# A change to a kernel

A Trainium2 kernel in raw Bass for eight cores. Each change is traced through the code before it is run; then its result is given, and at the end why.

## The inputs

The reference program's inputs, by name, type and shape, before any split over the cores:

~~~text
dense_ctx: float32 [2048, 16]
ids: int32 [2048, 32]
tbl_0: float32 [12500, 256]
tbl_1: float32 [1000, 256]
tbl_2: float32 [1250, 256]
tbl_3: float32 [12500, 256]
tbl_4: float32 [1250, 256]
tbl_5: float32 [1250, 256]
tbl_6: float32 [1000, 256]
tbl_7: float32 [12500, 256]
tbl_8: float32 [12500, 256]
tbl_9: float32 [1250, 256]
tbl_10: float32 [1250, 256]
tbl_11: float32 [1250, 256]
tbl_12: float32 [1250, 256]
tbl_13: float32 [1250, 256]
tbl_14: float32 [1250, 256]
tbl_15: float32 [1250, 256]
tbl_16: float32 [1250, 256]
tbl_17: float32 [12500, 256]
tbl_18: float32 [1000, 256]
tbl_19: float32 [1250, 256]
tbl_20: float32 [12500, 256]
tbl_21: float32 [12500, 256]
tbl_22: float32 [1250, 256]
tbl_23: float32 [1000, 256]
tbl_24: float32 [1000, 256]
tbl_25: float32 [1000, 256]
tbl_26: float32 [1250, 256]
tbl_27: float32 [1250, 256]
tbl_28: float32 [1000, 256]
tbl_29: float32 [1250, 256]
tbl_30: float32 [1250, 256]
tbl_31: float32 [1000, 256]
W_top1: float32 [512, 512]
b_top1: float32 [512]
W_top2: float32 [512, 256]
b_top2: float32 [256]
W_top3: float32 [256, 1]
~~~

## The kernel

This version passes the check below. Parts that the changes do not touch are left out, as marked.

~~~python
from contextlib import ExitStack
import concourse.bass as bass
from concourse import mybir
P = 128
F32 = mybir.dt.float32
F32R = mybir.dt.float32r
I32 = mybir.dt.int32
U32 = mybir.dt.uint32
ALU = mybir.AluOpType
ACT = mybir.ActivationFunctionType
CORES = 8
N_FEAT = 32
DEPTH = 256
HALVES = DEPTH // P
N_DENSE = 16
TILES = 2
ROWS = TILES * P
LOOKED = (1, 6, 18, 23, 24, 25)
N_LOOK = len(LOOKED)
GATHERED = tuple(f for f in range(N_FEAT) if f not in LOOKED)
F = len(GATHERED)
SLOTS = GATHERED + LOOKED
ROW_TILES = 8
CHUNKS = 2 * N_LOOK
CHUNK_TILES = ROW_TILES // 2
GATHERS = ROWS * F // P
UNITS = GATHERS // 2
UNIT = 2 * P
LAST_UNIT = UNITS - 1
SPLIT_FROM = 1
SPLIT_CHUNK = 2 * SPLIT_FROM
PART_RING = 3
assert UNITS * UNIT == ROWS * F
X_RING = 28
PACE = 320
PACE_LAST, LAST_GATHERS = 80, 4
ONEHOT_RING = 4
STAGE_RING = 8
QUAD = P // N_FEAT
Q = P // QUAD
QUADS = TILES * Q
GROUP = 4
TILE_GROUPS = Q // GROUP
K_TILES = 4
B = 8
BLOCKS = ((8, 0), (16, 0), (24, 0), (24, 16))
SQUARES = (8, 24)
EARLY_BLOCKS, LATE_BLOCKS = (1, 2), (0, 3)
T_COLUMNS = (slice(16, 24), slice(24, 32), slice(0, 16))
T_PIECES = len(T_COLUMNS)
WARM_FIRST, WARM_IDS, WARM_LAST = 16, 8, 8
FIRST_CHUNKS = 3
LOOK_AT = {0: tuple(range(FIRST_CHUNKS)), **{step: (FIRST_CHUNKS + step - 1,) for step in range(1, CHUNKS - FIRST_CHUNKS + 1)}}
DOTS_FROM = CHUNKS - FIRST_CHUNKS
ONEHOTS_AHEAD = 2
QUADS_A_STEP = 5
def copied_at(step):
    if step < DOTS_FROM:
        return (step - 1,) if step > 0 else ()
    return (step - 1, step) if step == DOTS_FROM else (step,)
def quads_until(step):
    if step < DOTS_FROM:
        return 0
    whole = UNIT * min(step, UNITS) // F // QUAD
    return whole if step >= UNITS else min(whole, QUADS_A_STEP * (step - DOTS_FROM + 1))
HALF_QUADS = (UNIT * LAST_UNIT + P) // F // QUAD
assert QUADS - GROUP < HALF_QUADS < QUADS
GROUP_STARTS = (*range(0, QUADS, GROUP), HALF_QUADS, QUADS)
GROUPS = len(GROUP_STARTS) - 1
GROUPS_UNTIL_TILE = (TILE_GROUPS, GROUPS)
PAIR = 2 * N_FEAT
PAIRED_FROM = 13
def group_of(q):
    g = max(g for g in range(GROUPS) if GROUP_STARTS[g] <= q)
    return g, q - GROUP_STARTS[g], GROUP_STARTS[g + 1] - GROUP_STARTS[g]
def groups_until(step):
    return sum(end <= quads_until(step) for end in GROUP_STARTS[1:])
FIRST_DONE = next(step for step in range(UNITS) if quads_until(step) >= Q)
STAGES = (None, None, "turn", "layer1a", "layer1b", "layer2", "layer3")
FIRST_TILE_AT = {FIRST_DONE + k: what for k, what in enumerate(STAGES)}
LAYER1_PARTS = {"layer1a": (0, 1), "layer1b": (2, 3)}
def by_dve(u):
    if u <= DOTS_FROM:
        return u % 2 == 0
    if FIRST_DONE < u <= FIRST_DONE + 2:
        return False
    return u % 2 == 0 and u != LAST_UNIT
def copied_by_dve(u):
    return sum(by_dve(v) or v == LAST_UNIT for v in range(u))
def copied_by_act(u):
    return sum(not by_dve(v) for v in range(u))
def unit_spans(u, at=0, end=UNIT):
    spans = []
    while at < end:
        row, slot = divmod(UNIT * u + at, F)
        left = end - at
        if slot or left < F:
            piece = (at, row, 1, slot, min(F - slot, left))
        else:
            piece = (at, row, left // F, 0, F)
        spans.append(piece)
        at += piece[2] * piece[4]
    return spans
def row_places():
    return [(q // Q, Q * j + q % Q) for q in range(QUADS) for j in range(QUAD)]
def operand_rows():
    def row(a, b):
        i, m = sorted((SLOTS[a], SLOTS[b]))
        return i * (2 * N_FEAT - i - 1) // 2 + (m - i - 1)
    n_pairs = N_FEAT * (N_FEAT - 1) // 2
    rows = []
# ... lines 112 to 122 left out
def build(nc, ids, ids_looked, joined, tables, dense, w1, b1, w2, b2, w3, y):
    H1, H2 = w1.shape[2], w2.shape[2]
    M1, M2 = H1 // P, H2 // P
    TABLE_P = tables[0].shape[0]
    TABLE_SPLIT = TABLE_P // 16 * 16
    with ExitStack() as ctx:
        def sb(name, shape, dt=F32):
            return ctx.enter_context(nc.sbuf_tensor(name, shape, dt))
        def ps(name, shape):
            return ctx.enter_context(nc.psum_tensor(name, shape, F32))
        def sem(name):
            return ctx.enter_context(nc.semaphore(name))
        ids_sb = sb("ids_sb", [P, 2, GATHERS], I32)
        rows_sb = sb("rows_sb", [P, GATHERS], U32)
        X = sb("X", [P, X_RING, DEPTH])
        pace = sb("pace", [P, PACE])
        XT = sb("XT", [P, HALVES, ROWS, N_FEAT])
        ids_row = XT[0:1, 0, 0:N_LOOK * ROWS // N_FEAT, :].bitcast(I32).rearrange("p b f -> p (b f)").rearrange("p (n r) -> p n r", n=N_LOOK)
        ids_f32 = sb("ids_f32", [1, N_LOOK, ROWS], F32R)
        ones = sb("ones", [1, P], F32R)
        ones_f32 = sb("ones_f32", [1, P])
        row_of = sb("row_of", [P, ROW_TILES])
        stage = [sb(f"stage{k}", [P, CHUNK_TILES, DEPTH]) for k in range(STAGE_RING)]
        def chunk_of(q):
            return stage[q % STAGE_RING][0:TABLE_P, :, :]
        onehot = [sb(f"onehot{k}", [P, CHUNK_TILES, ROWS], F32R) for k in range(ONEHOT_RING)]
        part_hi = [sb(f"part_hi{k}", [P, CHUNK_TILES, DEPTH], F32R) for k in range(PART_RING)]
        part_lo = [sb(f"part_lo{k}", [P, CHUNK_TILES, DEPTH], F32R) for k in range(PART_RING)]
        Z = sb("Z", [P, N_FEAT, Q])
        T = sb("T", [P, 2, N_FEAT, N_FEAT // 2])
        TT = sb("TT", [P, K_TILES, P])
        h1 = sb("h1", [P, M1, P])
# ... lines 155 to 162 left out
        ident = sb("ident", [P, P])
        below = sb("below", [P, B, B])
        xt_ps = [ps(f"xt_ps{k}", [P, HALVES, UNIT]) for k in range(2)]
        dots_ps = [ps(f"dots_ps{k}", [P, GROUP, P]) for k in range(2)]
        def turned_rows(u, h):
            return xt_ps[u % 2][:, h, :]
        def last_rows(e, h):
            if e == 0:
                return xt_ps[LAST_UNIT % 2][:, h, 0:P]
            return (xt_ps[1 - LAST_UNIT % 2][:, 0, 0:P], banks[0][:, 0, :])[h]
        banks = [ps(f"bank{k}", [P, 4, P]) for k in range(4)]
        look_ps = [[banks[h][:, 2 * k:2 * k + 2, :].rearrange("p a b -> p (a b)") for h in range(HALVES)] for k in range(2)]
        PAIR_TILES = CHUNK_TILES // 2
# ... lines 176 to 179 left out
        TURNED_AT = {EARLY_BLOCKS[0]: (0, 0), EARLY_BLOCKS[1]: (1, 0), LATE_BLOCKS[0]: (2, 0), LATE_BLOCKS[1]: (2, 1)}
        H2_BANK = (0, 1)
        Y_BANK = 2
        WARM_BANK, WARM_BANK_EARLY = 3, 1
        ids_ps = [dots_ps[n // 2 % 2][:, 2 * (n % 2):2 * (n % 2) + 2, :].rearrange("p a b -> p (a b)") for n in range(N_LOOK)]
        ID_PAIRS = (N_LOOK + 1) // 2
        ids_landed = sem("ids_landed")
        ids_row_landed = sem("ids_row_landed")
        ids_f32_ready = sem("ids_f32_ready")
        ones_ready = sem("ones_ready")
        ids_spread = sem("ids_spread")
        chunk_landed = [sem(f"chunk_landed{q}") for q in range(CHUNKS)]
        dense_landed = sem("dense_landed")
        w1_landed = sem("w1_landed")
        w2_landed = sem("w2_landed")
        small_landed = sem("small_landed")
        gathered = [sem(f"gathered{g}") for g in range(GATHERS)]
        paced = sem("paced")
        rows_ready = sem("rows_ready")
        row_of_ready = sem("row_of_ready")
        onehot_ready = sem("onehot_ready")
        looked_up = sem("looked_up")
        hi_ready = sem("hi_ready")
        x_staged = sem("x_staged")
        lo_ready = sem("lo_ready")
        looked_stored = sem("looked_stored")
        ident_zeroed = sem("ident_zeroed")
        ident_ready = sem("ident_ready")
        below_ready = sem("below_ready")
        turned = sem("turned")
# ... lines 210 to 231 left out
        def _(sp):
            def load_chunk(q):
                n, c = divmod(q, 2)
                if q >= STAGE_RING:
                    freed = q - STAGE_RING
                    if freed < SPLIT_CHUNK:
                        sp.wait_ge(looked_up, HALVES * (freed + 1))
                    else:
                        sp.wait_ge(x_staged, 2 * (freed - SPLIT_CHUNK + 1))
                for rows in (slice(0, TABLE_SPLIT), slice(TABLE_SPLIT, TABLE_P)):
                    sp.dma_start(stage[q % STAGE_RING][rows, :, :],
                                 tables[n][rows, CHUNK_TILES * c:CHUNK_TILES * (c + 1), :]).then_inc(chunk_landed[q], 16)
            sp.dma_start(ids_sb[:, :, :], ids).then_inc(ids_landed, 16)
            sp.dma_start(ids_row[:, :, :], ids_looked).then_inc(ids_row_landed, 16)
            for q in range(CHUNKS):
                load_chunk(q)
            sp.dma_start(dense_sb[:, :, :], dense).then_inc(dense_landed, 16)
            sp.dma_start(w1_sb[:, :, :], w1).then_inc(w1_landed, 16)
            sp.dma_start(w2_sb[:, :, :], w2).then_inc(w2_landed, 16)
            sp.dma_start(b1_sb[:, :], b1).then_inc(small_landed, 16)
            sp.dma_start(b2_sb[:, :], b2).then_inc(small_landed, 16)
            sp.dma_start(w3_sb[:, :], w3).then_inc(small_landed, 16)
            sp.wait_ge(y_ready, TILES)
            sp.dma_start(y, y_sb[:, :, :].rearrange("o t b -> o (t b)")).then_inc(y_stored, 16)
            sp.wait_ge(y_stored, 16)
        @block.gpsimd
        def _(pool):
            pool.iota(row_of[:, :], pattern=[[1, ROW_TILES]], base=0, channel_multiplier=ROW_TILES,
                      allow_small_or_imprecise_dtypes=True).then_inc(row_of_ready, 1)
            pool.memset(ones_f32[:, :], 1.0).then_inc(ones_ready, 1)
            pool.memset(ident[:, :], 0.0).then_inc(ident_zeroed, 1)
            pool.wait_ge(ident_zeroed, 1)
            pool.affine_select(out=ident[:, :], in_=ident[:, :], compare_op=ALU.not_equal, fill=1.0,
                               base=0, pattern=[[-1, P]], channel_multiplier=1).then_inc(ident_ready, 1)
            pool.memset(below[:, :, :], 1.0).then_inc(below_ready, 1)
            pool.wait_ge(below_ready, 1)
            pool.affine_select(out=below[:, :, :], in_=below[:, :, :], compare_op=ALU.is_gt, fill=0.0, base=0,
                               pattern=[[1, B], [-1, B]], channel_multiplier=0).then_inc(below_ready, 1)
            pool.wait_ge(rows_ready, 1)
            for g in range(GATHERS):
                if g > 0:
                    if g >= X_RING and g % 2 == 0:
                        pool.wait_ge(turned, (g - X_RING) // 2 + 1)
                    length = PACE_LAST if g >= GATHERS - LAST_GATHERS else PACE
                    pool.memset(pace[:, 0:length], 0.0).then_inc(paced, 1)
                    pool.wait_ge(paced, g)
                pool.indirect_dma_start(
                    X[:, g % X_RING, :], None, joined, bass.IndirectOffsetOnAxis(rows_sb[:, g:g + 1], 0)
                ).then_inc(gathered[g], 16)
        @block.tensor
        def _(pe):
            def wait_copied(u):
                if copied_by_dve(u):
                    pe.wait_ge(xt_by_dve, copied_by_dve(u))
                if copied_by_act(u):
                    pe.wait_ge(xt_by_act, copied_by_act(u))
            def turn_unit(u):
                if u >= 2:
                    wait_copied(u - 1)
                for e in range(2):
                    g = 2 * u + e
                    pe.wait_ge(gathered[g], 16)
                    for h in range(HALVES):
                        last = pe.transpose(turned_rows(u, h)[:, e * P:(e + 1) * P], X[:, g % X_RING, h * P:(h + 1) * P],
                                            ident[:, :])
                last.then_inc(turned, 1)
            def turn_half(e):
                if e == 0:
                    wait_copied(LAST_UNIT - 1)
                else:
                    wait_copied(LAST_UNIT)
                    pe.wait_ge(y_ready, 1)
                g = 2 * LAST_UNIT + e
                pe.wait_ge(gathered[g], 16)
                for h in range(HALVES):
                    last = pe.transpose(last_rows(e, h), X[:, g % X_RING, h * P:(h + 1) * P], ident[:, :])
                last.then_inc(turned, 1)
            def keep_warm(turns, bank):
                for _ in range(turns):
                    pe.transpose(banks[bank][:, 0, :], ident[:, :], ident[:, :])
            def spread_ids(pair):
                if pair >= 2:
                    pe.wait_ge(onehot_ready, 4 * (pair - 1))
                tables_left = min(2, N_LOOK - 2 * pair)
                pe.matmul(dots_ps[pair % 2][:, 0:2 * tables_left, :].rearrange("p a b -> p (a b)"), ones[:, :],
                          ids_f32[:, 2 * pair:2 * pair + tables_left, :].rearrange("p n b -> p (n b)"),
                          start=True, stop=True).then_inc(ids_spread, 1)
            def look_up(q):
                n, c = divmod(q, 2)
                pe.wait_ge(chunk_landed[q], 32)
                pe.wait_ge(onehot_ready, q + 1)
                if n < SPLIT_FROM:
                    for h in range(HALVES):
                        if c == 0 and n > 0:
                            pe.wait_ge(looked_stored, HALVES * (n - 1) + h + 1)
                        for r in range(CHUNK_TILES):
                            last = pe.matmul(look_ps[n % 2][h], chunk_of(q)[:, r, h * P:(h + 1) * P],
                                             onehot[q % ONEHOT_RING][0:TABLE_P, r, :].bitcast(F32),
                                             start=(c == 0 and r == 0), stop=(c == 1 and r == CHUNK_TILES - 1))
                        last.then_inc(looked_up, 1)
                    return
                at = q - SPLIT_CHUNK
                for part, ready, count in ((part_hi, hi_ready, at + 1), (part_lo, lo_ready, 2 * at + 2)):
                    pe.wait_ge(ready, count)
                    for h in range(HALVES):
                        if c == 0 and part is part_hi:
                            pe.wait_ge(looked_stored, HALVES * (n - 1) + h + 1)
                        for r in range(CHUNK_TILES):
                            last = pe.matmul(look_ps[n % 2][h], part[q % PART_RING][0:TABLE_P, r, h * P:(h + 1) * P],
                                             onehot[q % ONEHOT_RING][0:TABLE_P, r, :],
                                             start=(c == 0 and part is part_hi and r == 0),
                                             stop=(c == 1 and part is part_lo and r == CHUNK_TILES - 1))
                        if part is part_lo:
                            last.then_inc(looked_up, 1)
            def dots(first, end):
                for q in range(first, end):
                    g, place, size = group_of(q)
                    if q == 0:
                        pe.wait_ge(looked_stored, HALVES * N_LOOK)
                    if g >= 2 and place == 0:
                        pe.wait_ge(z_by_dve, g - 1)
                        pe.wait_ge(z_by_act, g - 1)
                    for h in range(HALVES):
                        if g >= PAIRED_FROM:
                            for p in range(QUAD // 2):
                                rows = XT[:, h, QUAD * q + 2 * p:QUAD * q + 2 * (p + 1), :].rearrange("p b f -> p (b f)")
                                last = pe.matmul(dots_ps[g % 2][PAIR * p:PAIR * (p + 1), place, 0:PAIR], rows, rows,
                                                 start=(h == 0), stop=(h == HALVES - 1))
                            continue
                        rows = XT[:, h, QUAD * q:QUAD * (q + 1), :].rearrange("p b f -> p (b f)")
                        last = pe.matmul(dots_ps[g % 2][:, place, :], rows, rows,
                                         start=(h == 0), stop=(h == HALVES - 1))
                    if place == size - 1:
                        last.then_inc(dots_done, 1)
            def turn_c(t, blocks):
                if t > 0:
                    pe.wait_ge(y_ready, t)
                for k in blocks:
                    bank, place = TURNED_AT[k]
                    m0, i0 = BLOCKS[k]
                    if k in EARLY_BLOCKS:
                        pe.wait_ge(z_turned, T_PIECES * t + EARLY_BLOCKS.index(k) + 1)
                    else:
                        pe.wait_ge(t_ready, t + 1)
                    pe.transpose(turn_banks[t][bank][:, place, :], T[:, i0 // (2 * B), m0:m0 + B, :].rearrange("p m i -> p (m i)"),
                                 ident[:, :]).then_inc(c_turned, 1)
            def layer1(t, m, blocks):
                for k in blocks:
                    if k in EARLY_BLOCKS:
                        pe.wait_ge(tt_by_act, len(EARLY_BLOCKS) * t + EARLY_BLOCKS.index(k) + 1)
                    else:
                        pe.wait_ge(tt_by_dve, t + 1)
                    last = pe.matmul(banks[m][:, m, :], w1_sb[:, k, m * P:(m + 1) * P], TT[:, k, :],
                                     start=(k == EARLY_BLOCKS[0]), stop=(k == LATE_BLOCKS[-1]))
                if LATE_BLOCKS[-1] in blocks:
                    last.then_inc(h1_summed, 1)
            def layer2(t):
                for k in range(M1):
                    if k == 0:
                        pe.wait_ge(h1_by_dve, M1 // 2 * t + 1)
                    pe.wait_ge((h1_by_act, h1_by_dve)[k % 2], M1 // 2 * t + k // 2 + 1)
                    for m in range(M2):
                        last = pe.matmul(banks[H2_BANK[m]][:, m, :], w2_sb[:, k, m * P:(m + 1) * P], h1[:, k, :],
                                         start=(k == 0), stop=(k == M1 - 1))
                        if k == M1 - 1:
                            last.then_inc(h2_summed, 1)
            def layer3(t):
                for k in range(M2):
                    pe.wait_ge((h2_by_act, h2_by_dve)[k], t + 1)
                    last = pe.matmul(banks[Y_BANK][0:1, 3, :], w3_sb[:, k:k + 1], h2[:, k, :],
                                     start=(k == 0), stop=(k == M2 - 1))
                last.then_inc(y_summed, 1)
            pe.wait_ge(ident_ready, 1)
            keep_warm(WARM_FIRST, WARM_BANK_EARLY)
            for pair in range(2):
                pe.wait_ge(ids_f32_ready, pair + 2)
                spread_ids(pair)
            keep_warm(WARM_IDS, WARM_BANK_EARLY)
            for step in range(UNITS):
                for q in LOOK_AT.get(step, ()):
                    look_up(q)
                    if q % 4 == 3 and q // 4 + 2 < ID_PAIRS:
                        spread_ids(q // 4 + 2)
                if step != LAST_UNIT:
                    turn_unit(step)
                else:
                    turn_half(0)
                if quads_until(step) > quads_until(step - 1):
                    wait_copied(step)
                    dots(quads_until(step - 1), quads_until(step))
                what = FIRST_TILE_AT.get(step)
                if what == "turn":
                    turn_c(0, EARLY_BLOCKS + LATE_BLOCKS)
                if what == "layer1a":
# ... lines 426 to 432 left out
                if what == "layer3":
                    layer3(0)
            pe.wait_ge(xt_by_dve, copied_by_dve(LAST_UNIT) + 1)
            dots(quads_until(UNITS - 1), HALF_QUADS)
            turn_half(1)
            pe.wait_ge(xt_by_dve, copied_by_dve(LAST_UNIT) + 2)
            pe.wait_ge(xt_by_act, copied_by_act(UNITS))
            dots(HALF_QUADS, QUADS)
            keep_warm(WARM_LAST, WARM_BANK)
# ... lines 442 to 451 left out
        def copy_turned(engine_copy, u):
            for at, row, rows, slot, slots in unit_spans(u):
                done = engine_copy(XT[:, :, row:row + rows, slot:slot + slots],
                                   xt_ps[u % 2][:, :, at:at + rows * slots].rearrange("p h (b f) -> p h b f", f=slots))
            return done
        def copy_last_turned(engine_copy, e, h):
            for at, row, rows, slot, slots in unit_spans(LAST_UNIT, e * P, (e + 1) * P):
                done = engine_copy(XT[:, h, row:row + rows, slot:slot + slots],
                                   last_rows(e, h)[:, at - e * P:at - e * P + rows * slots].rearrange("p (b f) -> p b f", f=slots))
            return done
        def copy_dots(engine_copy, g, samples):
            first, size = GROUP_STARTS[g] % Q, GROUP_STARTS[g + 1] - GROUP_STARTS[g]
            for j in samples:
                lanes = slice(N_FEAT * j, N_FEAT * (j + 1))
                at = N_FEAT * (j % 2) if g >= PAIRED_FROM else N_FEAT * j
                done = engine_copy(Z[lanes, :, first:first + size].rearrange("p m q -> p q m"),
                                   dots_ps[g % 2][lanes, 0:size, at:at + N_FEAT])
            return done
        @block.vector
        def _(dve):
            def make_onehot(q):
                n, c = divmod(q, 2)
                if c == 0:
                    dve.wait_ge(ids_spread, n // 2 + 1)
                if q >= ONEHOT_RING:
                    dve.wait_ge(looked_up, HALVES * (q - ONEHOT_RING + 1))
                rows = row_of[0:TABLE_P, CHUNK_TILES * c:CHUNK_TILES * (c + 1)].rearrange("p (r o) -> p r o", o=1)
                each = ids_ps[n][0:TABLE_P, :].rearrange("p (o b) -> p o b", o=1)
                shape = [TABLE_P, CHUNK_TILES, ROWS]
                dve.tensor_tensor(onehot[q % ONEHOT_RING][0:TABLE_P, :, :], each.broadcast_to(shape), rows.broadcast_to(shape),
                                  ALU.is_equal).then_inc(onehot_ready, 1)
            def make_lo(q):
                at = q - SPLIT_CHUNK
                if at >= PART_RING:
                    dve.wait_ge(looked_up, HALVES * (q - PART_RING + 1))
                dve.wait_ge(hi_ready, at + 1)
                for b in range(2):
                    tiles = slice(PAIR_TILES * b, PAIR_TILES * (b + 1))
                    dve.wait_ge(x_staged, 2 * at + b + 1)
                    dve.tensor_tensor(part_lo[q % PART_RING][0:TABLE_P, tiles, :], x_ps[b][0:TABLE_P],
                                      part_hi[q % PART_RING][0:TABLE_P, tiles, :].bitcast(F32),
                                      ALU.subtract).then_inc(lo_ready, 1)
            def group_dots(g):
                dve.wait_ge(dots_done, g + 1)
                copy_dots(dve.tensor_copy, g, range(0, QUAD // 2)).then_inc(z_by_dve, 1)
            def turn_z(t):
                dve.wait_ge(z_by_dve, GROUPS_UNTIL_TILE[t])
                dve.wait_ge(z_by_act, GROUPS_UNTIL_TILE[t])
                if t > 0:
                    dve.wait_ge(c_turned, K_TILES * t)
                for columns in T_COLUMNS:
                    dve.transpose(T[:, :, columns, :].rearrange("p c m i -> p m c i"), Z[:, columns, :]).then_inc(z_turned, 1)
                if t == 0:
                    dve.wait_ge(below_ready, 2)
                    dve.wait_ge(dense_landed, 16)
                dve.wait_ge(z_turned, T_PIECES * (t + 1))
                def square(m):
                    return T[:, m // (2 * B), m:m + B, m % (2 * B):m % (2 * B) + B]
                for m in SQUARES:
                    done = dve.copy_predicated(square(m), below[:, :, :].bitcast(U32), square(m - B))
                done.then_inc(squares_set, 1)
                dve.wait_ge(squares_set, t + 1)
                for s, m in enumerate(SQUARES):
                    half = T[:, m // (2 * B), :, :].rearrange("p m i -> p (m i)")
                    at = m * 2 * B + m % (2 * B)
                    diagonal = half[:, at:at + (B - 1) * (2 * B + 1) + 1:2 * B + 1]
                    done = dve.tensor_copy(diagonal, dense_sb[:, t, B * s:B * s + B])
                done.then_inc(t_ready, 1)
            def operand(t):
                dve.wait_ge(c_turned, K_TILES * (t + 1))
                dve.tensor_copy(TT[:, 0:K_TILES:3, :], turn_banks[t][2][:, 0:2, :]).then_inc(tt_by_dve, 1)
            def relu1(t, m):
                dve.wait_ge(h1_summed, M1 * t + m + 1)
                dve.tensor_scalar(h1[:, m, :], banks[m][:, m, :], b1_sb[:, m:m + 1], 0.0,
                                  ALU.add, ALU.max).then_inc(h1_by_dve, 1)
            def relu2(t):
                m = 1
                dve.wait_ge(h2_summed, M2 * t + m + 1)
                dve.tensor_scalar(h2[:, m, :], banks[H2_BANK[m]][:, m, :], b2_sb[:, m:m + 1], 0.0,
                                  ALU.add, ALU.max).then_inc(h2_by_dve, 1)
            dve.wait_ge(ids_landed, 16)
            dve.tensor_tensor(rows_sb[:, :], ids_sb[:, 0, :], ids_sb[:, 1, :], ALU.add).then_inc(rows_ready, 1)
            dve.wait_ge(row_of_ready, 1)
            for q in range(ONEHOT_RING):
                make_onehot(q)
            for step in range(UNITS):
                for q in LOOK_AT.get(step, ()):
                    if ONEHOT_RING <= q + ONEHOTS_AHEAD < CHUNKS:
                        make_onehot(q + ONEHOTS_AHEAD)
                    if q >= SPLIT_CHUNK:
                        make_lo(q)
                for u in copied_at(step):
                    if by_dve(u):
                        dve.wait_ge(turned, u + 1)
                        copy_turned(dve.tensor_copy, u).then_inc(xt_by_dve, 1)
                if step == LAST_UNIT:
                    dve.wait_ge(turned, UNITS)
                    for h in range(HALVES):
                        done = copy_last_turned(dve.tensor_copy, 0, h)
                    done.then_inc(xt_by_dve, 1)
                for g in range(groups_until(step - 1), groups_until(step)):
                    group_dots(g)
                    if g == TILE_GROUPS - 1:
                        turn_z(0)
                what = FIRST_TILE_AT.get(step)
                if what == "turn":
                    operand(0)
                if what == "layer1a":
# ... lines 560 to 563 left out
                if what == "layer2":
                    relu2(0)
            dve.wait_ge(turned, UNITS + 1)
            copy_last_turned(dve.tensor_copy, 1, 0).then_inc(xt_by_dve, 1)
            for g in range(groups_until(UNITS - 1), GROUPS):
# ... lines 569 to 575 left out
        def _(act):
            def copy(dst, src):
                return act.activation(dst, src, ACT.Copy)
            def make_hi(q):
                at = q - SPLIT_CHUNK
                act.wait_ge(chunk_landed[q], 32)
                if at >= PART_RING:
                    act.wait_ge(looked_up, HALVES * (q - PART_RING + 1))
                copy(part_hi[q % PART_RING][0:TABLE_P], chunk_of(q)).then_inc(hi_ready, 1)
                for b in range(2):
                    if at > 0:
                        act.wait_ge(lo_ready, 2 * (at - 1) + b + 1)
                    copy(x_ps[b][0:TABLE_P], chunk_of(q)[:, PAIR_TILES * b:PAIR_TILES * (b + 1), :]).then_inc(x_staged, 1)
            def store_looked(n):
                for h in range(HALVES):
                    act.wait_ge(looked_up, HALVES * (2 * n + 1) + h + 1)
                    copy(XT[:, h, :, F + n], look_ps[n % 2][h]).then_inc(looked_stored, 1)
            def group_dots(g):
                act.wait_ge(dots_done, g + 1)
                if g == TILE_GROUPS:
                    act.wait_ge(z_turned, T_PIECES)
                copy_dots(copy, g, range(QUAD // 2, QUAD)).then_inc(z_by_act, 1)
            def operand(t):
                for e, k in enumerate(EARLY_BLOCKS):
                    act.wait_ge(c_turned, K_TILES * t + e + 1)
                    copy(TT[:, k, :], turn_banks[t][e][:, 0, :]).then_inc(tt_by_act, 1)
            def relu1(t, m):
                act.wait_ge(h1_summed, M1 * t + m + 1)
                act.activation(h1[:, m, :], banks[m][:, m, :], ACT.Relu,
                               bias=b1_sb[:, m:m + 1]).then_inc(h1_by_act, 1)
            def relu2(t):
                m = 0
                act.wait_ge(h2_summed, M2 * t + m + 1)
                act.activation(h2[:, m, :], banks[H2_BANK[m]][:, m, :], ACT.Relu,
                               bias=b2_sb[:, m:m + 1]).then_inc(h2_by_act, 1)
            def out(t):
                act.wait_ge(y_summed, t + 1)
                copy(y_sb[:, t, :], banks[Y_BANK][0:1, 3, :]).then_inc(y_ready, 1)
            act.wait_ge(ones_ready, 1)
            copy(ones[:, :], ones_f32[:, :]).then_inc(ids_f32_ready, 1)
            act.wait_ge(ids_row_landed, 16)
            for tables_of in (slice(0, 2), slice(2, N_LOOK)):
                copy(ids_f32[:, tables_of, :], ids_row[:, tables_of, :]).then_inc(ids_f32_ready, 1)
            for step in range(UNITS):
                for q in LOOK_AT.get(step, ()):
                    if q >= SPLIT_CHUNK:
# ... lines 622 to 624 left out
                for u in copied_at(step):
                    if u == DOTS_FROM:
                        store_looked(N_LOOK - 1)
                    if u != LAST_UNIT and not by_dve(u):
                        act.wait_ge(turned, u + 1)
                        copy_turned(copy, u).then_inc(xt_by_act, 1)
                for g in range(groups_until(step - 1), groups_until(step)):
                    group_dots(g)
                what = FIRST_TILE_AT.get(step)
                if what == "turn":
                    operand(0)
                if what == "layer1a":
                    act.wait_ge(small_landed, 48)
                for m in LAYER1_PARTS.get(what, ()):
                    if m % 2 == 0:
# ... lines 640 to 642 left out
                if what == "layer3":
                    out(0)
            act.wait_ge(turned, UNITS + 1)
            copy_last_turned(copy, 1, 1).then_inc(xt_by_act, 1)
            for g in range(groups_until(UNITS - 1), GROUPS):
                group_dots(g)
# ... lines 649 to 653 left out
def kernel(**inputs):
# ... lines 655 to 659 left out
    def given(name, parts):
        parts = [np.ascontiguousarray(a) for a in parts]
        for arrays, a in zip(per_core, parts):
            arrays[name] = a
        return nc.dram_tensor(name, parts[0].shape, mybir.dt.from_np(parts[0].dtype), kind="ExternalInput").ap()
    def same(name, a):
        return given(name, [np.ascontiguousarray(a)] * CORES)
    joined = [np.asarray(inputs[f"tbl_{f}"]) for f in GATHERED]
    before = np.cumsum([0] + [t.shape[0] for t in joined[:-1]]).astype(np.int32)
    def pairs(a):
        return a.reshape(GATHERS, P).T
    ids_in = np.asarray(inputs["ids"])
    assert ids_in.shape[0] == CORES * ROWS
    ids = ids_in[:, list(GATHERED)].reshape(CORES, ROWS, F)
    before = pairs(np.broadcast_to(before, (ROWS, F)))
    ids = given("ids", [np.stack([pairs(ids[c]), before], axis=1) for c in range(CORES)])
    ids_looked = given("ids_looked", list(ids_in[:, list(LOOKED)].reshape(CORES, ROWS, N_LOOK).transpose(0, 2, 1)[:, None]))
    joined = same("joined", np.concatenate(joined, axis=0))
    tables = [np.asarray(inputs[f"tbl_{f}"]) for f in LOOKED]
    tables = [same(f"tbl_{f}", t.reshape(-1, ROW_TILES, DEPTH)) for f, t in zip(LOOKED, tables)]
    tile, lane = np.array(row_places()).T
    dense_in = np.asarray(inputs["dense_ctx"]).reshape(CORES, ROWS, N_DENSE)
    dense = np.empty((CORES, P, TILES, N_DENSE), dense_in.dtype)
    dense[:, lane, tile] = dense_in
    dense = given("dense_ctx", list(dense))
    def by_partition(w):
        return w.reshape(-1, P, w.shape[1]).transpose(1, 0, 2)
# ... lines 687 to 691 left out
    y = nc.dram_tensor("y", (1, ROWS), F32, kind="ExternalOutput").ap()
# ... lines 693 to 697 left out
~~~

## The check

Each version is built for the chip and then run in the instruction-level simulator with its race detector on. The run must end, and the outputs must be finite and agree with the reference within bounds. A version can fail by a data race, a semaphore race, a deadlock, NaN or inf, wrong values, a read of memory that it has not written, or a refusal by the build. The simulator fills memory that was never written with NaN and refuses most reads of bytes that still belong to an earlier tile.

## Change 1, to the kernel above

~~~diff
--- before.py
+++ after.py
@@ -15,27 +15,45 @@
 N_DENSE = 16
 TILES = 2
 ROWS = TILES * P
-LOOKED = (1, 6, 18, 23, 24, 25)
-N_LOOK = len(LOOKED)
-GATHERED = tuple(f for f in range(N_FEAT) if f not in LOOKED)
-F = len(GATHERED)
-SLOTS = GATHERED + LOOKED
+LOOKED = (1, 6, 18, 23, 24)
+SWING = (25, 28, 31)
+N_LOOK, N_SWING = len(LOOKED), len(SWING)
+GATHERED = tuple(f for f in range(N_FEAT) if f not in LOOKED + SWING)
+SLOTS = GATHERED + SWING + LOOKED
+F_OF_TILE = (len(GATHERED) + N_SWING, len(GATHERED))
+LOOK_SLOT = F_OF_TILE[0]
+SWING_SLOT = F_OF_TILE[1]
 ROW_TILES = 8
 CHUNKS = 2 * N_LOOK
+ALL_CHUNKS = CHUNKS + 2 * N_SWING
 CHUNK_TILES = ROW_TILES // 2
-GATHERS = ROWS * F // P
-UNITS = GATHERS // 2
+GATHERS = sum(F_OF_TILE)
 UNIT = 2 * P
+UNITS = (GATHERS + 1) // 2
 LAST_UNIT = UNITS - 1
+FIRST_TILE_END = P * F_OF_TILE[0]
 SPLIT_FROM = 1
 SPLIT_CHUNK = 2 * SPLIT_FROM
 PART_RING = 3
-assert UNITS * UNIT == ROWS * F
-X_RING = 28
+STAGE_RING = 7
+assert GATHERS % 2 == 1 and FIRST_TILE_END % UNIT == P
+def unit_start(u):
+    return 0 if u == 0 else P + UNIT * (u - 1)
+def unit_size(u):
+    return P if u == 0 else UNIT
+def unit_gathers(u):
+    return (0,) if u == 0 else (2 * u - 1, 2 * u)
+def unit_of(g):
+    return (g + 1) // 2
+def place_of(at):
+    if at < FIRST_TILE_END:
+        f = F_OF_TILE[0]
+        return at // f, at % f, f
+    f, at = F_OF_TILE[1], at - FIRST_TILE_END
+    return P + at // f, at % f, f
+X_RING = 24
 PACE = 320
-PACE_LAST, LAST_GATHERS = 80, 4
 ONEHOT_RING = 4
-STAGE_RING = 8
 QUAD = P // N_FEAT
 Q = P // QUAD
 QUADS = TILES * Q
@@ -48,12 +66,18 @@
 EARLY_BLOCKS, LATE_BLOCKS = (1, 2), (0, 3)
 T_COLUMNS = (slice(16, 24), slice(24, 32), slice(0, 16))
 T_PIECES = len(T_COLUMNS)
-WARM_FIRST, WARM_IDS, WARM_LAST = 16, 8, 8
+WARM_FIRST, WARM_IDS, WARM_LAST = 20, 14, 8
 FIRST_CHUNKS = 3
 LOOK_AT = {0: tuple(range(FIRST_CHUNKS)), **{step: (FIRST_CHUNKS + step - 1,) for step in range(1, CHUNKS - FIRST_CHUNKS + 1)}}
 DOTS_FROM = CHUNKS - FIRST_CHUNKS
 ONEHOTS_AHEAD = 2
 QUADS_A_STEP = 5
+SWING_FROM = DOTS_FROM + 1
+SWING_AT = {SWING_FROM + k: CHUNKS + k for k in range(2 * N_SWING)}
+SWING_SUM_AT = {SWING_FROM + 2 * n + 2: n for n in range(N_SWING)}
+SWING_STORE_AT = {SWING_FROM + 2 * n + 3: n for n in range(N_SWING)}
+SECOND_TILE_FROM = SWING_FROM + 2 * N_SWING + 1
+SWING_ONEHOT_FROM = 2
 def copied_at(step):
     if step < DOTS_FROM:
         return (step - 1,) if step > 0 else ()
@@ -61,15 +85,20 @@
 def quads_until(step):
     if step < DOTS_FROM:
         return 0
-    whole = UNIT * min(step, UNITS) // F // QUAD
-    return whole if step >= UNITS else min(whole, QUADS_A_STEP * (step - DOTS_FROM + 1))
-HALF_QUADS = (UNIT * LAST_UNIT + P) // F // QUAD
+    if step >= UNITS:
+        return QUADS
+    row, _, _ = place_of(unit_start(step) + unit_size(step))
+    whole = row // QUAD
+    if step < SECOND_TILE_FROM:
+        whole = min(whole, Q)
+    return min(whole, QUADS_A_STEP * (step - DOTS_FROM + 1))
+HALF_QUADS = place_of(unit_start(LAST_UNIT) + P)[0] // QUAD
 assert QUADS - GROUP < HALF_QUADS < QUADS
 GROUP_STARTS = (*range(0, QUADS, GROUP), HALF_QUADS, QUADS)
 GROUPS = len(GROUP_STARTS) - 1
 GROUPS_UNTIL_TILE = (TILE_GROUPS, GROUPS)
 PAIR = 2 * N_FEAT
-PAIRED_FROM = 13
+PAIRED_FROM = GROUPS - 2
 def group_of(q):
     g = max(g for g in range(GROUPS) if GROUP_STARTS[g] <= q)
     return g, q - GROUP_STARTS[g], GROUP_STARTS[g + 1] - GROUP_STARTS[g]
@@ -89,15 +118,16 @@
     return sum(by_dve(v) or v == LAST_UNIT for v in range(u))
 def copied_by_act(u):
     return sum(not by_dve(v) for v in range(u))
-def unit_spans(u, at=0, end=UNIT):
+def unit_spans(u, at=0, end=None):
+    end = unit_size(u) if end is None else end
     spans = []
     while at < end:
-        row, slot = divmod(UNIT * u + at, F)
+        row, slot, f = place_of(unit_start(u) + at)
         left = end - at
-        if slot or left < F:
-            piece = (at, row, 1, slot, min(F - slot, left))
+        if slot or left < f:
+            piece = (at, row, 1, slot, min(f - slot, left))
         else:
-            piece = (at, row, left // F, 0, F)
+            piece = (at, row, left // f, 0, f)
         spans.append(piece)
         at += piece[2] * piece[4]
     return spans
@@ -137,8 +167,9 @@
         X = sb("X", [P, X_RING, DEPTH])
         pace = sb("pace", [P, PACE])
         XT = sb("XT", [P, HALVES, ROWS, N_FEAT])
-        ids_row = XT[0:1, 0, 0:N_LOOK * ROWS // N_FEAT, :].bitcast(I32).rearrange("p b f -> p (b f)").rearrange("p (n r) -> p n r", n=N_LOOK)
-        ids_f32 = sb("ids_f32", [1, N_LOOK, ROWS], F32R)
+        IDS = N_LOOK * ROWS + N_SWING * P
+        ids_row = XT[0:1, 0, 0:IDS // N_FEAT, :].bitcast(I32).rearrange("p b f -> p (b f)")
+        ids_f32 = sb("ids_f32", [1, IDS], F32R)
         ones = sb("ones", [1, P], F32R)
         ones_f32 = sb("ones_f32", [1, P])
         row_of = sb("row_of", [P, ROW_TILES])
@@ -146,8 +177,11 @@
         def chunk_of(q):
             return stage[q % STAGE_RING][0:TABLE_P, :, :]
         onehot = [sb(f"onehot{k}", [P, CHUNK_TILES, ROWS], F32R) for k in range(ONEHOT_RING)]
-        part_hi = [sb(f"part_hi{k}", [P, CHUNK_TILES, DEPTH], F32R) for k in range(PART_RING)]
-        part_lo = [sb(f"part_lo{k}", [P, CHUNK_TILES, DEPTH], F32R) for k in range(PART_RING)]
+        swing_onehot = [sb(f"swing_onehot{k}", [P, CHUNK_TILES, P], F32R) for k in range(2 * N_SWING)]
+        parts = [sb(f"parts{k}", [P, CHUNK_TILES, 2, DEPTH], F32R) for k in range(PART_RING)]
+        part_hi = [part[:, :, 0, :] for part in parts]
+        part_lo = [part[:, :, 1, :] for part in parts]
+        swing_rows = [sb(f"swing_rows{k}", [P, DEPTH]) for k in range(2)]
         Z = sb("Z", [P, N_FEAT, Q])
         T = sb("T", [P, 2, N_FEAT, N_FEAT // 2])
         TT = sb("TT", [P, K_TILES, P])
@@ -181,14 +215,21 @@
         H2_BANK = (0, 1)
         Y_BANK = 2
         WARM_BANK, WARM_BANK_EARLY = 3, 1
-        ids_ps = [dots_ps[n // 2 % 2][:, 2 * (n % 2):2 * (n % 2) + 2, :].rearrange("p a b -> p (a b)") for n in range(N_LOOK)]
-        ID_PAIRS = (N_LOOK + 1) // 2
+        def ids_at(bank, first, count):
+            return dots_ps[bank][:, :, :].rearrange("p a b -> p (a b)")[:, first:first + count]
+        ids_ps = [ids_at(n // 2 % 2, ROWS * (n % 2), ROWS) for n in range(N_LOOK)]
+        swing_ids_ps = [ids_at(0, ROWS, P), ids_at(0, ROWS + P, P), ids_at(1, 0, P)]
+        SWING_IDS_SPREAD = (3, 3, 4)
+        IDS_A_SPREAD = 2 * ROWS
+        SPREADS = (IDS + IDS_A_SPREAD - 1) // IDS_A_SPREAD
+        def swing_sums(n):
+            return banks[n % 2][:, :, :].rearrange("p a b -> p (a b)")
         ids_landed = sem("ids_landed")
         ids_row_landed = sem("ids_row_landed")
         ids_f32_ready = sem("ids_f32_ready")
         ones_ready = sem("ones_ready")
         ids_spread = sem("ids_spread")
-        chunk_landed = [sem(f"chunk_landed{q}") for q in range(CHUNKS)]
+        chunk_landed = [sem(f"chunk_landed{q}") for q in range(ALL_CHUNKS)]
         dense_landed = sem("dense_landed")
         w1_landed = sem("w1_landed")
         w2_landed = sem("w2_landed")
@@ -203,6 +244,10 @@
         x_staged = sem("x_staged")
         lo_ready = sem("lo_ready")
         looked_stored = sem("looked_stored")
+        swing_onehot_ready = sem("swing_onehot_ready")
+        swing_summed = sem("swing_summed")
+        swing_turned = sem("swing_turned")
+        swing_stored = sem("swing_stored")
         ident_zeroed = sem("ident_zeroed")
         ident_ready = sem("ident_ready")
         below_ready = sem("below_ready")
@@ -242,8 +287,8 @@
                     sp.dma_start(stage[q % STAGE_RING][rows, :, :],
                                  tables[n][rows, CHUNK_TILES * c:CHUNK_TILES * (c + 1), :]).then_inc(chunk_landed[q], 16)
             sp.dma_start(ids_sb[:, :, :], ids).then_inc(ids_landed, 16)
-            sp.dma_start(ids_row[:, :, :], ids_looked).then_inc(ids_row_landed, 16)
-            for q in range(CHUNKS):
+            sp.dma_start(ids_row[:, :], ids_looked).then_inc(ids_row_landed, 16)
+            for q in range(ALL_CHUNKS):
                 load_chunk(q)
             sp.dma_start(dense_sb[:, :, :], dense).then_inc(dense_landed, 16)
             sp.dma_start(w1_sb[:, :, :], w1).then_inc(w1_landed, 16)
@@ -270,10 +315,9 @@
             pool.wait_ge(rows_ready, 1)
             for g in range(GATHERS):
                 if g > 0:
-                    if g >= X_RING and g % 2 == 0:
-                        pool.wait_ge(turned, (g - X_RING) // 2 + 1)
-                    length = PACE_LAST if g >= GATHERS - LAST_GATHERS else PACE
-                    pool.memset(pace[:, 0:length], 0.0).then_inc(paced, 1)
+                    if g >= X_RING:
+                        pool.wait_ge(turned, unit_of(g - X_RING) + 1)
+                    pool.memset(pace[:, :], 0.0).then_inc(paced, 1)
                     pool.wait_ge(paced, g)
                 pool.indirect_dma_start(
                     X[:, g % X_RING, :], None, joined, bass.IndirectOffsetOnAxis(rows_sb[:, g:g + 1], 0)
@@ -288,8 +332,7 @@
             def turn_unit(u):
                 if u >= 2:
                     wait_copied(u - 1)
-                for e in range(2):
-                    g = 2 * u + e
+                for e, g in enumerate(unit_gathers(u)):
                     pe.wait_ge(gathered[g], 16)
                     for h in range(HALVES):
                         last = pe.transpose(turned_rows(u, h)[:, e * P:(e + 1) * P], X[:, g % X_RING, h * P:(h + 1) * P],
@@ -301,7 +344,7 @@
                 else:
                     wait_copied(LAST_UNIT)
                     pe.wait_ge(y_ready, 1)
-                g = 2 * LAST_UNIT + e
+                g = unit_gathers(LAST_UNIT)[e]
                 pe.wait_ge(gathered[g], 16)
                 for h in range(HALVES):
                     last = pe.transpose(last_rows(e, h), X[:, g % X_RING, h * P:(h + 1) * P], ident[:, :])
@@ -309,12 +352,11 @@
             def keep_warm(turns, bank):
                 for _ in range(turns):
                     pe.transpose(banks[bank][:, 0, :], ident[:, :], ident[:, :])
-            def spread_ids(pair):
-                if pair >= 2:
-                    pe.wait_ge(onehot_ready, 4 * (pair - 1))
-                tables_left = min(2, N_LOOK - 2 * pair)
-                pe.matmul(dots_ps[pair % 2][:, 0:2 * tables_left, :].rearrange("p a b -> p (a b)"), ones[:, :],
-                          ids_f32[:, 2 * pair:2 * pair + tables_left, :].rearrange("p n b -> p (n b)"),
+            def spread_ids(k):
+                if k >= 2:
+                    pe.wait_ge(onehot_ready, 4 * (k - 1))
+                count = min(IDS_A_SPREAD, IDS - IDS_A_SPREAD * k)
+                pe.matmul(ids_at(k % 2, 0, count), ones[:, :], ids_f32[:, IDS_A_SPREAD * k:IDS_A_SPREAD * k + count],
                           start=True, stop=True).then_inc(ids_spread, 1)
             def look_up(q):
                 n, c = divmod(q, 2)
@@ -343,10 +385,29 @@
                                              stop=(c == 1 and part is part_lo and r == CHUNK_TILES - 1))
                         if part is part_lo:
                             last.then_inc(looked_up, 1)
+            def look_up_swing(q):
+                n, c = divmod(q - CHUNKS, 2)
+                pe.wait_ge(hi_ready, q - SPLIT_CHUNK + 1)
+                pe.wait_ge(lo_ready, 2 * (q - SPLIT_CHUNK) + 2)
+                if c == 0 and n >= 2:
+                    pe.wait_ge(swing_stored, n - 1)
+                for r in range(CHUNK_TILES):
+                    last = pe.matmul(swing_sums(n), swing_onehot[q - CHUNKS][0:TABLE_P, r, :],
+                                     parts[q % PART_RING][0:TABLE_P, r, :, :].rearrange("p k d -> p (k d)"),
+                                     start=(c == 0 and r == 0), stop=(c == 1 and r == CHUNK_TILES - 1))
+                last.then_inc(looked_up, HALVES)
+            def turn_swing(n):
+                pe.wait_ge(swing_summed, n + 1)
+                for h in range(HALVES):
+                    last = pe.transpose(banks[n % 2][:, h, :], swing_rows[n % 2][:, h * P:(h + 1) * P], ident[:, :])
+                last.then_inc(swing_turned, 1)
             def dots(first, end):
                 for q in range(first, end):
                     g, place, size = group_of(q)
+                    if q == Q:
+                        pe.wait_ge(swing_stored, N_SWING)
                     if q == 0:
+                        pe.wait_ge(swing_onehot_ready, 2 * N_SWING)
                         pe.wait_ge(looked_stored, HALVES * N_LOOK)
                     if g >= 2 and place == 0:
                         pe.wait_ge(z_by_dve, g - 1)
@@ -403,14 +464,14 @@
                 last.then_inc(y_summed, 1)
             pe.wait_ge(ident_ready, 1)
             keep_warm(WARM_FIRST, WARM_BANK_EARLY)
-            for pair in range(2):
-                pe.wait_ge(ids_f32_ready, pair + 2)
-                spread_ids(pair)
+            for k in range(2):
+                pe.wait_ge(ids_f32_ready, k + 2)
+                spread_ids(k)
             keep_warm(WARM_IDS, WARM_BANK_EARLY)
             for step in range(UNITS):
                 for q in LOOK_AT.get(step, ()):
                     look_up(q)
-                    if q % 4 == 3 and q // 4 + 2 < ID_PAIRS:
+                    if q % 4 == 3:
                         spread_ids(q // 4 + 2)
                 if step != LAST_UNIT:
                     turn_unit(step)
@@ -419,6 +480,10 @@
                 if quads_until(step) > quads_until(step - 1):
                     wait_copied(step)
                     dots(quads_until(step - 1), quads_until(step))
+                if step in SWING_SUM_AT:
+                    turn_swing(SWING_SUM_AT[step])
+                if step in SWING_AT:
+                    look_up_swing(SWING_AT[step])
                 what = FIRST_TILE_AT.get(step)
                 if what == "turn":
                     turn_c(0, EARLY_BLOCKS + LATE_BLOCKS)
@@ -480,6 +545,20 @@
                 shape = [TABLE_P, CHUNK_TILES, ROWS]
                 dve.tensor_tensor(onehot[q % ONEHOT_RING][0:TABLE_P, :, :], each.broadcast_to(shape), rows.broadcast_to(shape),
                                   ALU.is_equal).then_inc(onehot_ready, 1)
+            def make_swing_onehot(k):
+                n, c = divmod(k, 2)
+                dve.wait_ge(ids_spread, SWING_IDS_SPREAD[n])
+                rows = row_of[0:TABLE_P, CHUNK_TILES * c:CHUNK_TILES * (c + 1)].rearrange("p (r o) -> p r o", o=1)
+                each = swing_ids_ps[n][0:TABLE_P, :].rearrange("p (o b) -> p o b", o=1)
+                shape = [TABLE_P, CHUNK_TILES, P]
+                dve.tensor_tensor(swing_onehot[k][0:TABLE_P, :, :], each.broadcast_to(shape), rows.broadcast_to(shape),
+                                  ALU.is_equal).then_inc(swing_onehot_ready, 1)
+            def sum_swing(n):
+                dve.wait_ge(looked_up, HALVES * (CHUNKS + 2 * n + 2))
+                if n >= 2:
+                    dve.wait_ge(swing_turned, n - 1)
+                hi, lo = swing_sums(n)[:, 0:DEPTH], swing_sums(n)[:, DEPTH:2 * DEPTH]
+                dve.tensor_tensor(swing_rows[n % 2][:, :], hi, lo, ALU.add).then_inc(swing_summed, 1)
             def make_lo(q):
                 at = q - SPLIT_CHUNK
                 if at >= PART_RING:
@@ -540,6 +619,8 @@
                         make_onehot(q + ONEHOTS_AHEAD)
                     if q >= SPLIT_CHUNK:
                         make_lo(q)
+                if SWING_ONEHOT_FROM <= step < SWING_ONEHOT_FROM + 2 * N_SWING:
+                    make_swing_onehot(step - SWING_ONEHOT_FROM)
                 for u in copied_at(step):
                     if by_dve(u):
                         dve.wait_ge(turned, u + 1)
@@ -553,6 +634,10 @@
                     group_dots(g)
                     if g == TILE_GROUPS - 1:
                         turn_z(0)
+                if step in SWING_SUM_AT:
+                    sum_swing(SWING_SUM_AT[step])
+                if step + 1 in SWING_AT:
+                    make_lo(SWING_AT[step + 1])
                 what = FIRST_TILE_AT.get(step)
                 if what == "turn":
                     operand(0)
@@ -586,10 +671,13 @@
                     if at > 0:
                         act.wait_ge(lo_ready, 2 * (at - 1) + b + 1)
                     copy(x_ps[b][0:TABLE_P], chunk_of(q)[:, PAIR_TILES * b:PAIR_TILES * (b + 1), :]).then_inc(x_staged, 1)
+            def store_swing(n):
+                act.wait_ge(swing_turned, n + 1)
+                copy(XT[:, :, P:ROWS, SWING_SLOT + n], banks[n % 2][:, 0:HALVES, :]).then_inc(swing_stored, 1)
             def store_looked(n):
                 for h in range(HALVES):
                     act.wait_ge(looked_up, HALVES * (2 * n + 1) + h + 1)
-                    copy(XT[:, h, :, F + n], look_ps[n % 2][h]).then_inc(looked_stored, 1)
+                    copy(XT[:, h, :, LOOK_SLOT + n], look_ps[n % 2][h]).then_inc(looked_stored, 1)
             def group_dots(g):
                 act.wait_ge(dots_done, g + 1)
                 if g == TILE_GROUPS:
@@ -614,8 +702,8 @@
             act.wait_ge(ones_ready, 1)
             copy(ones[:, :], ones_f32[:, :]).then_inc(ids_f32_ready, 1)
             act.wait_ge(ids_row_landed, 16)
-            for tables_of in (slice(0, 2), slice(2, N_LOOK)):
-                copy(ids_f32[:, tables_of, :], ids_row[:, tables_of, :]).then_inc(ids_f32_ready, 1)
+            for some in (slice(0, IDS_A_SPREAD), slice(IDS_A_SPREAD, IDS)):
+                copy(ids_f32[:, some], ids_row[:, some]).then_inc(ids_f32_ready, 1)
             for step in range(UNITS):
                 for q in LOOK_AT.get(step, ()):
                     if q >= SPLIT_CHUNK:
@@ -628,8 +716,12 @@
                     if u != LAST_UNIT and not by_dve(u):
                         act.wait_ge(turned, u + 1)
                         copy_turned(copy, u).then_inc(xt_by_act, 1)
+                if step in SWING_STORE_AT:
+                    store_swing(SWING_STORE_AT[step])
                 for g in range(groups_until(step - 1), groups_until(step)):
                     group_dots(g)
+                if step + 1 in SWING_AT:
+                    make_hi(SWING_AT[step + 1])
                 what = FIRST_TILE_AT.get(step)
                 if what == "turn":
                     operand(0)
@@ -664,19 +756,24 @@
         return nc.dram_tensor(name, parts[0].shape, mybir.dt.from_np(parts[0].dtype), kind="ExternalInput").ap()
     def same(name, a):
         return given(name, [np.ascontiguousarray(a)] * CORES)
-    joined = [np.asarray(inputs[f"tbl_{f}"]) for f in GATHERED]
+    joined_of = SLOTS[:F_OF_TILE[0]]
+    joined = [np.asarray(inputs[f"tbl_{f}"]) for f in joined_of]
     before = np.cumsum([0] + [t.shape[0] for t in joined[:-1]]).astype(np.int32)
-    def pairs(a):
-        return a.reshape(GATHERS, P).T
+    def by_gather(a):
+        flat = [a[P * t:P * (t + 1), :f].ravel() for t, f in enumerate(F_OF_TILE)]
+        return np.concatenate(flat).reshape(GATHERS, P).T
     ids_in = np.asarray(inputs["ids"])
     assert ids_in.shape[0] == CORES * ROWS
-    ids = ids_in[:, list(GATHERED)].reshape(CORES, ROWS, F)
-    before = pairs(np.broadcast_to(before, (ROWS, F)))
-    ids = given("ids", [np.stack([pairs(ids[c]), before], axis=1) for c in range(CORES)])
-    ids_looked = given("ids_looked", list(ids_in[:, list(LOOKED)].reshape(CORES, ROWS, N_LOOK).transpose(0, 2, 1)[:, None]))
+    ids_in = ids_in.reshape(CORES, ROWS, N_FEAT)
+    before = by_gather(np.broadcast_to(before, (ROWS, len(joined_of))))
+    ids = given("ids", [np.stack([by_gather(ids_in[c][:, list(joined_of)]), before], axis=1) for c in range(CORES)])
+    def looked_ids(a):
+        parts = [a[:, f] for f in LOOKED] + [a[P:, f] for f in SWING]
+        return np.concatenate(parts)[None]
+    ids_looked = given("ids_looked", [looked_ids(ids_in[c]) for c in range(CORES)])
     joined = same("joined", np.concatenate(joined, axis=0))
-    tables = [np.asarray(inputs[f"tbl_{f}"]) for f in LOOKED]
-    tables = [same(f"tbl_{f}", t.reshape(-1, ROW_TILES, DEPTH)) for f, t in zip(LOOKED, tables)]
+    tables = [np.asarray(inputs[f"tbl_{f}"]) for f in LOOKED + SWING]
+    tables = [same(f"tbl_{f}", t.reshape(-1, ROW_TILES, DEPTH)) for f, t in zip(LOOKED + SWING, tables)]
     tile, lane = np.array(row_places()).T
     dense_in = np.asarray(inputs["dense_ctx"]).reshape(CORES, ROWS, N_DENSE)
     dense = np.empty((CORES, P, TILES, N_DENSE), dense_in.dtype)
~~~

### Trace

1. The hunks in order.
 - Constants: five looked features, three swing features; `F_OF_TILE` (27, 24), `GATHERS` 51, `UNITS` 26, `X_RING` 24, `STAGE_RING` 7.
 - Unit helpers: `unit_start`, `unit_size`, `unit_gathers`, `place_of`; unit 0 has one gather.
 - Schedule: `SWING_AT`, `SWING_SUM_AT`, `SWING_STORE_AT`, `SECOND_TILE_FROM`, a rewritten `quads_until`, `HALF_QUADS`, `PAIRED_FROM`, `unit_spans`.
 - SBUF: `ids_f32` flattened, `swing_onehot` x6, `parts` holding hi and lo side by side, `swing_rows` x2.
 - PSUM and semaphores: `ids_at` in `dots_ps`, `swing_sums` in banks 0 and 1, four swing semaphores, 16 `chunk_landed`.
 - SP loads 16 chunks; Pool waits by `unit_of`, with no short pace.
 - PE: `turn_unit`, `spread_ids`, `look_up_swing`, `turn_swing`, waits in `dots`.
 - DVE: `make_swing_onehot`, `sum_swing`, early `make_lo`. ACT: `store_swing`, early `make_hi`.
 - Host: ids and tables reordered.

2. Space. Visible bytes per partition: ids and rows 612, X 24576, pace 1280, XT 65536, ids_f32 6656, ones 1024, row_of 32, stage 28672, onehot 16384, swing_onehot 12288, parts 24576, swing_rows 2048, Z 4096, T 4096, TT 2048, h1 2048 (`M1` is 4 by `LAYER1_PARTS`), ident and below 768. That is 196740. The weights, dense, h2 and y allocations are left out. If w1 is 512 wide and w2 256 wide they take about 14.5 KB, giving about 211236 of the about 208 KiB that the Trainium skill's SBUF page leaves usable. Nothing printed overflows.

3. Id spreading. `IDS` = 1280 + 384 = 1664, so spreads cover 512, 512, 512 and 128. Is a bank overwritten early? Spread 2 follows q = 3 and waits `onehot_ready` 4; spread 3 follows q = 7 and waits 8, so looked tables 0-1 and 2-3 have been consumed. Swing ids 0 and 1 sit in spread 2 behind table 4, and swing 2 is in spread 3: `SWING_IDS_SPREAD = (3, 3, 4)` agrees. The first dots wait `swing_onehot_ready` 6, made in steps 2 to 7, before `dots_ps` is reused.

4. Stage ring and Pool. Chunk 7 waits `looked_up` 2 and chunk 9 waits `x_staged` 2; chunk 15 frees chunk 8 and waits `x_staged` 14, the second half of at = 6. ACT issues `make_hi`'s hi copy before those x copies on a strict FIFO queue. Gather 24 waits `turned` 1 (unit 0); gather 50 waits unit_of(26) + 1 = 14. Both match.

5. Swing path. `SWING_AT` maps steps 8..13 to chunks 10..15; sums at 10, 12, 14; stores at 11, 13, 15. Bank 0 holds swing 0 and 2: chunk 14 at step 12 waits `swing_stored` 1, set by ACT at step 11. Bank 1 holds swing 1 alone. `sum_swing(0)` waits `looked_up` 24, reached by chunk 11 at step 9. `turn_swing` waits `swing_summed` before overwriting the bank. Does ACT hang at step 11? `store_swing(0)` waits `swing_turned` 1, issued by PE at step 10. At step 15 the wait `swing_stored` 3 needs `turn_swing(2)` of step 14. No cycle. `make_hi(10)` at the end of step 7 waits `looked_up` 16, which is chunks 0..7.

6. The rewritten `quads_until`. The old body was `UNIT * min(step, UNITS) // F // QUAD`: rows complete from units 0..step-1. The new one takes `place_of(unit_start(step) + unit_size(step))`, the end of unit `step` itself. PE issues `turn_unit(step)`, then `wait_copied(step)`, whose counters run `for v in range(u)` and therefore cover units below `step` only. Does the cap `QUADS_A_STEP * (step - DOTS_FROM + 1)` hide the difference?
 - Step 7: cap 5; units 0..6 end at 1664, row 61, 15 quads. Safe.
 - Step 8: 10 against 1920 // 27 = 71, 17 quads. Safe.
 - Step 9: 15 against 2176 // 27 = 80, 20 quads. Safe.
 - Step 10: 20 against 2432 // 27 = 90, 22 quads. Safe.
 - Step 11: unit 11 ends at 2944, row 109, 27 quads, cap 25, so 25. Units 0..10 end at 2688, row 99, so 24 quads are whole.

7. Step 11 followed. PE runs `dots(20, 25)`. Quad 24 reads `XT[:, h, 96:100, :]`. Row 99 occupies positions 2673..2699, while unit 11 starts at 2688: slots 15..26 of row 99 are written by unit 11. `by_dve(11)` is false (11 is odd), so ACT writes them in `copy_turned(copy, u).then_inc(xt_by_act, 1)` after `turned` 12.
 PE has waited `wait_copied(11)`: `copied_by_act(11)` counts odd units below 11 (1, 3, 5, 7, 9), plus even units sent to ACT (none). Unit 11's increment is not required. Does another PE wait cover it? Quad 24 is group 6, place 0, which waits `z_by_dve` 5 and `z_by_act` 5, meaning group 4. Group 4 is quads 16..19, finished by PE at step 10; ACT's `group_dots(4)` belongs to step 10, before ACT's unit 11 copy. So nothing orders ACT's write of row 99 before PE's read. They are different engines, and the Trainium skill says the engines run in parallel and synchronize only through semaphores.

8. Later steps. Step 12: 29 quads, rows up to 115, against row 109 complete; unit 12 is copied by DVE and is not waited for. Step 13: 32 quads, row 127, with unit 13 outstanding. From step 15 the cap is slack (37 against 34 complete), so from step 16 on each step reads its own unit's rows without its wait.

9. The end. `quads_until(25)`: 128 + 256 * 25 = 6528, place (256, ...), 64 quads. `HALF_QUADS` = place_of(6400)[0] // 4 = 250 // 4 = 62. So step 25 issues `dots(61, 64)` before `turn_half(1)` has transposed the last gather. Rows 250..255 therefore have gathered slots that are certainly unwritten. After the loop `dots(64, 62)` is empty and `dots(62, 64)` runs a second time. DVE's `group_dots(16)` was satisfied by the first run, so the second run rewrites `dots_ps[0]` unordered with those reads. A hang does not follow: group 16 waits `z_by_dve` 15, already reached.

10. Which is met first? In step 11 the read may meet unwritten bytes or fresh data, depending on time: nine fp32 matmuls of quads 20..24 stand before the last accesses, so ACT may well land its copy in time. In either case the pair of accesses is unordered. Correcting the count: quad 24 is the fifth quad with two matmuls, so eight precede it; the finding is unchanged. The unwritten read at step 25 comes later.

11. Forecast. The swing machinery and rings close, and the builder has no visible ground to refuse. The fault is in `quads_until`, which counts one unit more than `wait_copied(step)` covers. The first visible effect is an unordered read of XT row 99 by PE against ACT's copy of unit 11 at step 11, on every schedule, and if ACT lands its copy in time a data race is expected to be reported first, ahead of the certain unwritten read at step 25.

Verdict before the run: it fails with a data race (chance of passing: 3 in 100).

### Result

The version was refused by the build.

~~~text
AssertionError: tensor_tensor: in0 and in1 cannot both be in PSUM; an instruction reads at most one non-scalar input from PSUM (copy one to SBUF first)
  line 790, in kernel: build(nc, ids, ids_looked, joined, tables, dense, w1, b1, w2, b2, w3, y)
  line 535, in build: @block.vector
  line 638, in _: sum_swing(SWING_SUM_AT[step])
  line 561, in sum_swing: dve.tensor_tensor(swing_rows[n % 2][:, :], hi, lo, ALU.add).then_inc(swing_summed, 1)
~~~

## Trying a fix

The message refuses `dve.tensor_tensor(swing_rows[n % 2][:, :], hi, lo, ALU.add)` at line 561, reached from line 638. The change added it. `hi` and `lo` are columns 0-255 and 256-511 of `swing_sums(n)`, one PSUM bank, so both tensor inputs lie in PSUM, where one may. One half must reach SBUF first, with a semaphore before the sum reads it; `swing_rows` already has the space and the reuse wait. Only `sum_swing` adds two PSUM halves. The refusal precedes any run, so the `quads_until` fault of trace steps 6 to 9 remains: it counts through the end of unit `step`, while `wait_copied(step)` covers units below it. Its limit must be `unit_start(step)`, which also keeps `quads_until(25)` at 61, below `HALF_QUADS` 62.

~~~diff
--- before.py
+++ after.py
@@ -88,5 +88,5 @@
     if step >= UNITS:
         return QUADS
-    row, _, _ = place_of(unit_start(step) + unit_size(step))
+    row, _, _ = place_of(unit_start(step))
     whole = row // QUAD
     if step < SECOND_TILE_FROM:
@@ -246,4 +246,5 @@
         looked_stored = sem("looked_stored")
         swing_onehot_ready = sem("swing_onehot_ready")
+        swing_copied = sem("swing_copied")
         swing_summed = sem("swing_summed")
         swing_turned = sem("swing_turned")
@@ -559,5 +560,7 @@
                     dve.wait_ge(swing_turned, n - 1)
                 hi, lo = swing_sums(n)[:, 0:DEPTH], swing_sums(n)[:, DEPTH:2 * DEPTH]
-                dve.tensor_tensor(swing_rows[n % 2][:, :], hi, lo, ALU.add).then_inc(swing_summed, 1)
+                dve.tensor_copy(swing_rows[n % 2][:, :], hi).then_inc(swing_copied, 1)
+                dve.wait_ge(swing_copied, n + 1)
+                dve.tensor_tensor(swing_rows[n % 2][:, :], lo, swing_rows[n % 2][:, :], ALU.add).then_inc(swing_summed, 1)
             def make_lo(q):
                 at = q - SPLIT_CHUNK
~~~

The sum now reads `lo` from PSUM and the copied half from SBUF, after `swing_copied`. Step 11 stops at quad 24, and quads 61 and 62-63 are issued once each after the loop. `FIRST_DONE` moves from 13 to 14, so the first tile's turn falls on step 16, after the wait for `swing_stored` 3 at step 15. One semaphore is added and no SBUF. The ACT block was not yet built, and the left-out `turn_banks` and `x_ps` lines remain the risk. Chance of passing: 85 in 100.

The patched version passed the check.

The pass bears out both mends together; neither was tested alone, and the patched version was not run on a chip. The patch cures the fault and gives up one DVE instruction's simplicity: a copy and a wait precede the sum. "One half must reach SBUF first" holds while a DVE instruction that takes both halves as tensor inputs does the addition. "Its limit must be `unit_start(step)`" is too strong: a lower limit would also be safe.

## Why change 1 failed

The deciding rule is in the message, and the Trainium skill's PSUM page gives VectorE the same limit of one tensor input from PSUM. Before the change no printed `tensor_tensor` broke it: `make_onehot` pairs `ids_ps` with `row_of`, which is in SBUF, and `make_lo` reads `part_hi`, also in SBUF, as its second tensor.

On a chip. The build refuses this version, so no program exists and nothing reaches a chip.

The trace in hindsight. Step 5 stopped short. It followed `sum_swing` only through a wait and its increment (`looked_up` 24, `swing_summed`) and never asked where its operands live. Step 11 then stated "the builder has no visible ground to refuse" without an operand check. The printed `swing_sums` and the skill's limit were enough before the run to see that the addition breaks a rule.

The second fault, in steps 6 to 9, holds at loop step 11, where 25 quads were allowed against 24 whole. The race itself was not run, since the build stopped first. The patched version does not have it: `place_of(unit_start(step))` gives 24 at loop step 11 and 61 at loop step 25.

Two details of the trace are false. Step 8 calls row 109 complete, but 2944 is 109 * 27 + 1, so row 108 is the last whole row. Step 9 calls the second run of `dots(62, 64)` unordered with the reads of group 16, but PE first waits for `xt_by_dve` at `copied_by_dve(LAST_UNIT) + 2` and `xt_by_act` at `copied_by_act(UNITS)`, and DVE and ACT issue those last copies after their `group_dots(16)` of loop step 25, each on an in-order queue. Step 11 ranked the race first although an error in building comes before any simulated access.

To carry over. When a change adds or alters a VectorE instruction with more than one tensor input, such as `tensor_tensor`, trace each tensor input through its helper views to the allocation, and check that at most one is in PSUM before studying waits.
